# A change to a kernel

A Trainium2 kernel in Tile for eight cores. Each change is traced through the code before it is run; then its result is given, and at the end why.

## The reference

~~~python
import numpy as np
import jax
import jax.numpy as jnp
def _softmax(x, axis=-1):
    return jax.nn.softmax(x, axis=axis)
def _gelu(x):
    return jax.nn.gelu(x, approximate=True)
def _silu(x):
    return jax.nn.silu(x)
def _sigmoid(x):
    return jax.nn.sigmoid(x)
def _layernorm(x, axis=-1, eps=1e-05):
    m = jnp.mean(x, axis=axis, keepdims=True)
    v = jnp.var(x, axis=axis, keepdims=True)
    return (x - m) / jnp.sqrt(v + eps)
def _scatter_add(tgt, idx, src, axis=0):
    return tgt.at[idx].add(src)
def _segment_sum(src, seg, n):
    return jax.ops.segment_sum(src, seg, n)
kernel_name = 'mk_adaln_d1_jaxref_r4_969ac7'
def setup_float32(seed: int=0):
    np.random.seed(seed)
    _w = jnp.asarray
    def _L0_attn_setup():
        import jax, jax.numpy as jnp
        import numpy as np
        HIDDEN = 512
        NUM_HEADS = 16
        HEAD_DIM = HIDDEN // NUM_HEADS
        RANK = 64
        BATCH = 1
        SEQ = 512
        key = jax.random.key(0)
        k1, k2, k3, k4, k5 = jax.random.split(key, 5)
        s_in = 0.02
        return {'hidden_states': jax.random.normal(k1, (BATCH, SEQ, HIDDEN), jnp.float32), 'Wq': jax.random.normal(k2, (RANK, HIDDEN), jnp.float32) * s_in, 'Wk': jax.random.normal(k3, (RANK, HIDDEN), jnp.float32) * s_in, 'Wv': jax.random.normal(k4, (HIDDEN, HIDDEN), jnp.float32) * s_in, 'Wo': jax.random.normal(k5, (HIDDEN, HIDDEN), jnp.float32) * s_in}
    _L0_attn_in = _L0_attn_setup()
    def _L0_ffn_setup():
        import math
        import jax, jax.numpy as jnp
        import numpy as np
        DIM = 512
        RANK = 8
        B, T = (4, 1024)
        def _orthogonal(key, n):
            a = jax.random.normal(key, (n, n), dtype=jnp.float32)
            q, r = jnp.linalg.qr(a)
            q = q * jnp.sign(jnp.diagonal(r))[None, :]
            return q
        key = jax.random.key(0)
        kx, kf = jax.random.split(key)
        x = jax.random.normal(kx, (B, T, DIM), dtype=jnp.float32)
        fkeys = jax.random.split(kf, RANK)
        factors = jnp.stack([_orthogonal(fkeys[r], DIM) * (r + 1) ** (-0.5) for r in range(RANK)])
        bias = jnp.zeros((DIM,), dtype=jnp.float32)
        return {'x': x, 'factors': factors, 'bias': bias}
    _L0_ffn_in = _L0_ffn_setup()
    _L0_c = _w((lambda *s: np.random.randn(*s).astype(np.float32) * 0.05)(4, 512))
    _L0_wmod = _w((lambda *s: np.random.randn(*s).astype(np.float32) * 0.05)(512, 6 * 512) * 512 ** (-0.5))
    _d = {'L0_attn_hidden_states': _L0_attn_in['hidden_states'], 'L0_attn_Wq': _L0_attn_in['Wq'], 'L0_attn_Wk': _L0_attn_in['Wk'], 'L0_attn_Wv': _L0_attn_in['Wv'], 'L0_attn_Wo': _L0_attn_in['Wo'], 'L0_ffn_factors': _L0_ffn_in['factors'], 'L0_ffn_bias': _L0_ffn_in['bias'], 'L0_c': _L0_c, 'L0_wmod': _L0_wmod}
    _x0 = _d['L0_attn_hidden_states']
    _d['L0_attn_hidden_states'] = jax.random.normal(jax.random.fold_in(jax.random.key(0), 1), (4, 1024, 512), dtype=_x0.dtype)
    del _x0
    return _d
def reference_float32(L0_attn_hidden_states, L0_attn_Wq, L0_attn_Wk, L0_attn_Wv, L0_attn_Wo, L0_ffn_factors, L0_ffn_bias, L0_c, L0_wmod):
    def _L0_attn_ref(hidden_states, Wq, Wk, Wv, Wo):
        import jax, jax.numpy as jnp
        import numpy as np
        HIDDEN = 512
        NUM_HEADS = 16
        HEAD_DIM = HIDDEN // NUM_HEADS
        RANK = 64
        BATCH = 1
        SEQ = 512
        b, s, _ = hidden_states.shape
        qf = hidden_states @ Wq.T
        kf = hidden_states @ Wk.T
        head_f = jnp.ones((NUM_HEADS, RANK), hidden_states.dtype)
        scores = jnp.einsum('hr,bir,bjr->bhij', head_f, qf, kf)
        attn = jax.nn.softmax(scores.astype(jnp.float32), axis=-1).astype(hidden_states.dtype)
        v = (hidden_states @ Wv.T).reshape(b, s, NUM_HEADS, HEAD_DIM).transpose(0, 2, 1, 3)
        out = jnp.einsum('bhij,bhjd->bhid', attn, v)
        out = out.transpose(0, 2, 1, 3).reshape(b, s, HIDDEN)
        return out @ Wo.T
    def _L0_ffn_ref(x, factors, bias):
        import math
        import jax, jax.numpy as jnp
        import numpy as np
        DIM = 512
        RANK = 8
        B, T = (4, 1024)
        def _orthogonal(key, n):
            a = jax.random.normal(key, (n, n), dtype=jnp.float32)
            q, r = jnp.linalg.qr(a)
            q = q * jnp.sign(jnp.diagonal(r))[None, :]
            return q
        rank = factors.shape[0]
        mixed = jnp.einsum('btd,rde->bte', x, factors)
        mixed = mixed / math.sqrt(rank) + bias
        return mixed
    x = L0_attn_hidden_states
    mod = (_silu(L0_c) @ L0_wmod).reshape(L0_c.shape[0], 6, 1, -1)
    sa, ca, ga, sb, cb, gb = (mod[:, 0], mod[:, 1], mod[:, 2], mod[:, 3], mod[:, 4], mod[:, 5])
    ga = (2 * (ga >= 0) - 1) * jnp.maximum(jnp.abs(ga), 0.25)
    gb = (2 * (gb >= 0) - 1) * jnp.maximum(jnp.abs(gb), 0.25)
    h = _layernorm(x, axis=-1) * (1 + ca) + sa
    x = x + ga * _L0_attn_ref(h, L0_attn_Wq, L0_attn_Wk, L0_attn_Wv, L0_attn_Wo)
    h = _layernorm(x, axis=-1) * (1 + cb) + sb
    x = x + gb * _L0_ffn_ref(h, L0_ffn_factors, L0_ffn_bias)
    return x
_drawn_inputs = setup_float32
def setup_float32(seed=0):
    import zlib
    import numpy as np
    out = dict(_drawn_inputs(seed))
    spreads = {'L0_ffn_bias': (0.0, 0.877)}
    factors = {'L0_attn_Wq': 7.96, 'L0_attn_Wk': 7.449, 'L0_attn_Wv': 7.243, 'L0_attn_Wo': 7.234}
    for name, (base, spread) in spreads.items():
        noise = np.random.default_rng([zlib.crc32(name.encode()), seed]).standard_normal(out[name].shape)
        drawn = base * np.exp(spread * noise) if base else spread * noise
        out[name] = jnp.asarray(drawn.astype(out[name].dtype))
    for name, factor in factors.items():
        out[name] = (out[name] * factor).astype(out[name].dtype)
    return out
def setup_inputs():
    return {k: jnp.asarray(v).astype(jnp.bfloat16) for k, v in setup_float32(0).items()}
def reference(**inputs):
    out = reference_float32(**{k: v.astype(jnp.float32) for k, v in inputs.items()})
    return jax.tree.map(lambda v: v.astype(jnp.bfloat16), out)
~~~

## The kernel

This version passes the check below.

~~~python
from concourse import bass, mybir
from concourse.libnrt import (
    PhysicalAddress,
    get_dma_mask_from_physical,
    logical_to_physical_core_id,
)
from concourse.kernels.custom_comms.operand import DstId, remote_transfer
from concourse.masks import make_identity
F32 = mybir.dt.float32
BF16 = mybir.dt.bfloat16
F16 = mybir.dt.float16
ALU = mybir.AluOpType
ACTF = mybir.ActivationFunctionType
ET = mybir.EngineType
AX = mybir.AxisListType
P = 128
D = 512
EPS = 1e-5
MAX_SCALE = 64.0
def input_shard_spec():
    cores = ("core_a", "core_b", "hbm")
    return {
        "L0_attn_hidden_states": (("core_a", "core_b"), "hbm", None),
        "L0_attn_Wo": (("core_b", "hbm"), None),
        "L0_ffn_factors": (None, ("core_b", "hbm"), None),
        "L0_wmod": (None, cores),
    }
class Route:
    def __init__(self, arm):
        self.arm = arm
        self.rank = arm.logical % 8
        self.first = arm.logical - self.rank
    def phys(self, rank):
        return logical_to_physical_core_id(self.first + rank, self.arm.node_id_4)
    def mask(self, rank):
        return get_dma_mask_from_physical(self.arm.pa.phys, self.phys(rank))
    def mask_between(self, src, dst):
        return get_dma_mask_from_physical(self.phys(src), self.phys(dst))
    def dst(self, rank):
        pa = PhysicalAddress.from_phys(self.phys(rank))
        return DstId(rid=pa.rid, pnc=pa.pnc)
    def die_masks(self):
        first = self.rank - self.rank % 4
        taken, res = 0, {}
        for k in sorted(
            range(first, first + 4), key=lambda k: (bin(self.mask(k)).count("1"), k)
        ):
            free = self.mask(k) & ~taken
            mine = [e for e in range(16) if free >> e & 1][:4]
            assert len(mine) == 4
            res[k] = sum(1 << e for e in mine)
            taken |= res[k]
        return res
def split(mask, n):
    engines = [e for e in range(16) if mask >> e & 1]
    return [sum(1 << e for e in engines[k::n]) for k in range(n)]
def arms(tc, engines):
    for arm in tc.SwitchCoreId(engines, n=256):
        yield Route(arm)
def kernel(tc, ins, outs):
    nc = tc.nc
    with (
        tc.sbuf_pool(name="const", bufs=1) as cp,
        tc.sbuf_pool(name="work", bufs=2) as wp,
        tc.psum_pool(name="ps", bufs=1) as pp,
        tc.manual_schedule(
            engines={ET.PE, ET.Activation, ET.DVE, ET.Pool, ET.SP}
        ),
    ):
        build(tc, nc, ins, outs[0], cp, wp, pp)
def build(tc, nc, ins, out, cp, wp, pp):
    def ps(tag, shape, dt, name):
        return pp.tile(shape, dt, name=name, tag=tag)
    def sb(shape, dt, name):
        return cp.tile(shape, dt, name=name)
    c_sb = sb([4, D], BF16, "c_sb")
    x_sb = sb([P, 4, D], BF16, "x_sb")
    wm_sb = sb([P, 4, 384], BF16, "wm_sb")
    wqk_sb = sb([P, D], BF16, "wqk_sb")
    wo_sb = sb([P, D], BF16, "wo_sb")
    wv_sb = sb([P, 4, D], BF16, "wv_sb")
    f_sb = sb([P, 8, D], BF16, "f_sb")
    bias_sb = sb([P, D], BF16, "bias_sb")
    x_in = ins["L0_attn_hidden_states"]
    nc.scalar.dma_start(out=c_sb[:], in_=ins["L0_c"][:, :])
    nc.sync.dma_start(out=x_sb[:, 0, :], in_=x_in[0, 0:P, :])
    nc.sync.dma_start(
        out=wm_sb[:], in_=ins["L0_wmod"][:, :].rearrange("(t p) c -> p t c", p=P)
    )
    for t in range(1, 4):
        nc.sync.dma_start(out=x_sb[:, t, :], in_=x_in[0, t * P : (t + 1) * P, :])
    nc.sync.dma_start(out=wqk_sb[0:64, :], in_=ins["L0_attn_Wq"][:, :])
    nc.sync.dma_start(out=wqk_sb[64:128, :], in_=ins["L0_attn_Wk"][:, :])
    nc.sync.dma_start(out=wo_sb[:], in_=ins["L0_attn_Wo"][:, :])
    for h in range(2):
        nc.sync.dma_start(
            out=wv_sb[:, :, h * 256 : (h + 1) * 256],
            in_=ins["L0_attn_Wv"][:, h * 256 : (h + 1) * 256].rearrange("(t p) d -> p t d", p=P),
        )
    id_b = sb([P, P], BF16, "id_b")
    id_h = sb([P, P], F16, "id_h")
    ones_row = sb([1, P], F16, "ones_row")
    ones_col = sb([P, 1], BF16, "ones_col")
    mhalf = sb([P, 4], F32, "mhalf")
    wake = sb([1, 1], F32, "wake")
    make_identity(nc, id_b[:])
    nc.vector.memset(wake[:], 0.0)
    nc.vector.memset(ones_row[:], 1.0)
    nc.vector.memset(ones_col[:], 1.0)
    nc.vector.memset(mhalf[:], -0.5)
    nc.scalar.activation(wake[:], wake[:], ACTF.Exp)
    nc.vector.tensor_copy(id_h[:], id_b[:])
    zeros = sb([P, D], BF16, "zeros")
    nc.vector.memset(zeros[:], 0.0)
    def spin(n):
        idle_ps = ps("x", [P, D], F32, "idle_ps")
        for _ in range(n):
            nc.tensor.matmul(idle_ps[:], lhsT=id_b[:], rhs=zeros[:], start=True, stop=True)
    def load_factors(lo, hi):
        nc.vector.memset(f_sb[0:1, lo:hi, 0:1], 0.0)
        for g in range(lo, hi, 2):
            nc.sync.dma_start(
                out=f_sb[:, g : g + 2, :],
                in_=ins["L0_ffn_factors"][g : g + 2, :, :].rearrange("r d e -> d r e"),
            )
    mrow = sb([1, 3072], F16, "mrow")
    grow = sb([8, 384], BF16, "grow")
    wvo = sb([P, 4, 4, P], BF16, "wvo")
    fsum = sb([P, 4, D], BF16, "fsum")
    ka = [sb([65, D], F16, f"ka{h}") for h in range(2)]
    vp = [sb([P, 4, D], BF16, f"vp{h}") for h in range(2)]
    recv = sb([P, 8, 4, D], BF16, "recv")
    qa = sb([65, D], F16, "qa")
    kb = sb([P, D], F16, "kb")
    q2 = sb([P, D], F16, "q2")
    for h in range(2):
        nc.vector.memset(ka[h][64:65, :], MAX_SCALE)
    shared = [mrow, grow, wvo, fsum, ka[1], kb, vp[1], recv]
    with tc.collective(
        replica_groups=[list(range(8))], shared_outs=[s[:] for s in shared], sems=20
    ) as cc:
        s_mod, s_g, s_f, s_k = cc.sems[0:4]
        s_wvo = cc.sems[4], cc.sems[19]
        s_v = cc.sems[5:8]
        s_o = cc.sems[8:18]
        s_l = cc.sems[18]
        spin(3)
        ct_ps = ps("r", [P, 4, 4], BF16, "ct_ps")
        for t in range(4):
            nc.tensor.transpose(
                ct_ps[:, t, :], c_sb[:, t * P : (t + 1) * P], id_b[0:4, 0:4]
            )
        ce = sb([P, 4, 4], F32, "ce")
        sct = sb([P, 4, 4, 2], BF16, "sct")
        nc.scalar.activation(ce[:], ct_ps[:], ACTF.Exp, scale=-1.0)
        st = sb([P, 4, 6], F32, "st")
        ag = sb([P, 4, 2], F32, "ag")
        rstd = sb([P, 4], F32, "rstd")
        ve = sb([P, 4], F32, "ve")
        xn = sb([P, 4, D], F16, "xn")
        ht = sb([P, 4, D], F16, "ht")
        tps = {}
        def stats(t):
            nc.vector.bn_stats(st[:, t, :], x_sb[:, t, :])
            nc.vector.bn_aggr(ag[:, t, :], st[:, t, :])
        def rsq(sl):
            nc.vector.tensor_scalar_add(ve[:, sl], ag[:, sl, 1], EPS)
            nc.gpsimd.tensor_tensor(
                out=rstd[:, sl], in0=ve[:, sl], in1=mhalf[:, sl], op=ALU.pow
            )
        def norm(t):
            nc.vector.tensor_scalar(
                out=xn[:, t, :], in0=x_sb[:, t, :], scalar1=ag[:, t, 0:1],
                scalar2=rstd[:, t : t + 1], op0=ALU.subtract, op1=ALU.mult,
            )
        def xpose(t):
            h = t // 2
            for n in range(2):
                if (h, n) not in tps:
                    tps[h, n] = ps("oxsy"[2 * h + n], [P, 2, 2, P], F16, f"tp{h}{n}")
            for dt in range(4):
                nc.tensor.transpose(
                    tps[h, dt % 2][:, dt // 2, t % 2, :], xn[:, t, dt * P : (dt + 1) * P], id_h[:]
                )
        stats(0)
        nc.vector.tensor_scalar_add(ce[:], ce[:], 1.0)
        nc.vector.reciprocal(ce[:], ce[:])
        for k in range(2):
            nc.vector.tensor_tensor(out=sct[:, :, :, k], in0=ct_ps[:], in1=ce[:], op=ALU.mult)
        spin(2)
        m_ps = ps("y", [8, 384], F32, "m_ps")
        for t in range(4):
            nc.tensor.matmul(
                m_ps[:], lhsT=sct[:, t, :, :].rearrange("p b k -> p (b k)"),
                rhs=wm_sb[:, t, :], start=t == 0, stop=t == 3,
            )
        spin(2)
        nc.vector.bn_stats(st[:, 1, :], x_sb[:, 1, :])
        nc.vector.bn_stats(st[:, 2, :], x_sb[:, 2, :])
        nc.vector.bn_aggr(ag[:, 1, :], st[:, 1, :])
        rsq(slice(0, 2))
        load_factors(0, 4)
        nc.vector.bn_stats(st[:, 3, :], x_sb[:, 3, :])
        nc.vector.bn_aggr(ag[:, 2, :], st[:, 2, :])
        mv = sb([8, 384], F16, "mv")
        mg = sb([8, 384], BF16, "mg")
        nc.scalar.copy(mv[:], m_ps[:])
        nc.scalar.copy(mg[:], m_ps[:])
        for src, dst, sem, to in (
            (mv, mrow, s_mod, "R S c -> S () (R c)"), (mg, grow, s_g, "R S c -> S R c")
        ):
            inc = cc.remote_dma_broadcast_einops(
                dst[:], src[:], remote_sem=sem, rearrange=to
            )
            cc.wait_inc(sem, inc, acquire=[dst[:]])
        nc.vector.bn_aggr(ag[:, 3, :], st[:, 3, :])
        rsq(slice(2, 4))
        wot = sb([P, 4, P], BF16, "wot")
        wot_ps = ps("s", [P, 4, P], BF16, "wot_ps")
        for ft in range(4):
            nc.tensor.transpose(wot_ps[:, ft, :], wo_sb[:, ft * P : (ft + 1) * P], id_b[:])
        nc.scalar.copy(wot[:], wot_ps[:])
        wqkt = sb([P, 4, P], BF16, "wqkt")
        wq_ps = ps("r", [P, 4, P], BF16, "wq_ps")
        for t in range(4):
            nc.tensor.transpose(wq_ps[:, t, :], wqk_sb[:, t * P : (t + 1) * P], id_b[:])
        nc.scalar.copy(wqkt[:], wq_ps[:])
        norm(0)
        norm(1)
        def send(pairs, local=None):
            for rt in arms(tc, [ET.Pool]):
                for to, src, dsts, sem in pairs:
                    if to == "die":
                        masks = rt.die_masks().items()
                    else:
                        peer = rt.rank ^ 1
                        masks = [(peer, m) for m in split(rt.mask(peer), len(dsts))]
                        assert sum(bin(m).count("1") for _, m in masks) == 16
                    cc.remote_dma_fused(
                        [
                            remote_transfer(
                                dst_ids=[rt.dst(k)], dma_engine_mask=m, remote_sem=sem.sem,
                                src=src, dst=dsts[n % len(dsts)](rt),
                            )
                            for n, (k, m) in enumerate(masks)
                        ],
                        local_sem=local,
                    )
        wvo_my = sb([P, 4, P], BF16, "wvo_my")
        def fuse(h, tag):
            w_ps = ps(tag, [P, 2, P], F32, f"wvo_ps{h}")
            for k in range(2):
                dt = h * 2 + k
                for ft in range(4):
                    nc.tensor.matmul(
                        w_ps[:, k, :], lhsT=wv_sb[:, ft, dt * P : (dt + 1) * P],
                        rhs=wot[:, ft, :], start=ft == 0, stop=ft == 3,
                    )
            dts = slice(h * 2, h * 2 + 2)
            nc.scalar.copy(wvo_my[:, dts, :], w_ps[:])
            send([("die", wvo_my[:, dts, :], [lambda rt: wvo[:, rt.rank % 4, dts, :]], s_wvo[h])], s_l)
            cc.wait_inc(s_wvo[h], 16, acquire=[wvo[:, :, dts, :]])
        one = ones_row[0:1, 0:1]
        mc_ps = ps("r", [P, 4, 4], F32, "mc_ps")
        def columns(k, ch, row, unit):
            for t in range(4):
                o = ch * D + t * P
                nc.tensor.matmul(
                    mc_ps[:, k, t : t + 1], lhsT=row[0:1, o : o + P], rhs=unit,
                    start=True, stop=True,
                )
        fuse(0, "y")
        xpose(0)
        load_factors(4, 8)
        norm(2)
        norm(3)
        xpose(1)
        fuse(1, "t")
        columns(0, 1, mrow, one)
        columns(1, 0, mrow, one)
        xpose(2)
        xpose(3)
        gs = sb([8, 384], BF16, "gs")
        ga = sb([8, 384], BF16, "ga")
        nc.vector.tensor_scalar(
            out=gs[:], in0=grow[:], scalar1=0.0, scalar2=-0.5, op0=ALU.is_ge, op1=ALU.add
        )
        nc.gpsimd.tensor_tensor(out=ga[:], in0=grow[:], in1=gs[:], op=ALU.mult)
        mcol = sb([P, 4, 4], F32, "mcol")
        nc.vector.tensor_scalar_add(mcol[:, 0, :], mc_ps[:, 0, :], 1.0)
        nc.vector.tensor_copy(mcol[:, 1, :], mc_ps[:, 1, :])
        def mod(dt, h):
            nc.vector.tensor_scalar(
                out=ht[:, dt, h * 256 : (h + 1) * 256], in0=tps[h, dt % 2][:, dt // 2, :, :],
                scalar1=mcol[:, 0, dt : dt + 1], scalar2=mcol[:, 1, dt : dt + 1],
                op0=ALU.mult, op1=ALU.add,
            )
        def mod_act(dt, h):
            nc.scalar.activation(
                ht[:, dt, h * 256 : (h + 1) * 256], tps[h, dt % 2][:, dt // 2, :, :],
                ACTF.Identity, bias=mcol[:, 1, dt : dt + 1], scale=mcol[:, 0, dt : dt + 1],
            )
        qk_ps = [ps(tag, [P, 256], F32, f"qk_ps{tag}") for tag in ("t", "o")]
        def queries(h, dts):
            for n, dt in enumerate(dts):
                nc.tensor.matmul(
                    qk_ps[h][:], lhsT=wqkt[:, dt, :], rhs=ht[:, dt, h * 256 : (h + 1) * 256],
                    start=n == 0, stop=n == 3,
                )
        mod(0, 0)
        mod_act(1, 0)
        mod(2, 0)
        mod_act(3, 0)
        nc.vector.tensor_scalar(
            out=ga[:], in0=ga[:], scalar1=0.125, scalar2=4.0, op0=ALU.max, op1=ALU.mult
        )
        nc.vector.tensor_tensor(out=ga[:], in0=ga[:], in1=gs[:], op=ALU.mult)
        mod_act(1, 1)
        mod(0, 1)
        mod_act(3, 1)
        mod(2, 1)
        queries(0, (0, 1, 2, 3))
        columns(2, 4, mrow, one)
        columns(3, 3, mrow, one)
        queries(1, (1, 0, 3, 2))
        g_bc = [sb([P, D], BF16, f"g_bc{k}") for k in range(2)]
        def evac(eng, dst, lo, h, to=0):
            o, a = dst[to : to + 64, h * 256 : (h + 1) * 256], qk_ps[h][lo : lo + 64, :]
            if eng is nc.scalar:
                eng.copy(o, a)
            else:
                eng.tensor_copy(o, a)
        def gate_rows(k, ch):
            first = ch * D // 384
            cut = 384 * (first + 1) - ch * D
            nc.sync.dma_start(
                out=g_bc[k][:, 0:cut],
                in_=ga[first : first + 1, 384 - cut :].unsqueeze(1).to_broadcast([1, P, cut]),
            )
            nc.sync.dma_start(
                out=g_bc[k][:, cut:],
                in_=ga[first + 1 : first + 2, 0 : D - cut].unsqueeze(1).to_broadcast([1, P, D - cut]),
            )
        gate_rows(0, 2)
        f_my = sb([P, D], BF16, "f_my")
        f4 = sb([P, 4, D], F16, "f4")
        f2 = sb([P, 2, D], F16, "f2")
        def add(out_ap, a, b, eng=nc.vector):
            eng.tensor_tensor(out=out_ap, in0=a, in1=b, op=ALU.add)
        add(f4[:, 0, :], f_sb[:, 0, :], f_sb[:, 2, :], nc.gpsimd)
        add(f4[:, 1, :], f_sb[:, 1, :], f_sb[:, 3, :], nc.gpsimd)
        evac(nc.scalar, ka[0], 64, 0)
        evac(nc.vector, ka[0], 64, 1)
        evac(nc.scalar, qa, 0, 0)
        evac(nc.scalar, q2, 0, 0, 64)
        send(
            [
                (
                    "peer", ka[0][0:64, :],
                    [lambda rt: ka[1][0:64, :], lambda rt: kb[64:128, :]], s_k,
                ),
            ]
        )
        cc.wait_inc(s_k, 16, acquire=[ka[1][0:64, :], kb[64:128, :]])
        gate_rows(1, 5)
        nc.vector.memset(bias_sb[0:1, 0:1], 0.0)
        nc.sync.dma_start(
            out=bias_sb[:], in_=ins["L0_ffn_bias"][:].unsqueeze(0).to_broadcast([P, D])
        )
        evac(nc.scalar, qa, 0, 1)
        evac(nc.scalar, q2, 0, 1, 64)
        cbsb = sb([P, 4, P], F16, "cbsb")
        def cb_rows():
            nc.gpsimd.tensor_scalar(
                out=cbsb[:, :, 0:64], in0=mcol[:, 2, :].unsqueeze(2).to_broadcast([P, 4, 64]),
                scalar1=1.0 / D, scalar2=None, op0=ALU.mult,
            )
            nc.gpsimd.tensor_copy(
                cbsb[:, :, 64:128], mcol[:, 3, :].unsqueeze(2).to_broadcast([P, 4, 64])
            )
        add(f4[:, 2:4, :], f4[:, 0:2, :], f_sb[:, 4:6, :])
        for k, plus in ((2, 1.0), (3, 0.0)):
            nc.vector.tensor_scalar(
                out=mcol[:, k, :], in0=mc_ps[:, k, :], scalar1=plus, scalar2=8.0 ** -0.5,
                op0=ALU.add, op1=ALU.mult,
            )
        v_t = {}
        def project(t, dts=range(4)):
            if t not in v_t:
                v_t[t] = ps("xyor"[t], [P, 4, P], F32, f"v_ps{t}")
            for dt in dts:
                nc.tensor.matmul(
                    v_t[t][:], lhsT=ht[:, dt, t * P : (t + 1) * P], rhs=wvo[:, :, dt, :],
                    start=dt == 0, stop=dt == 3,
                )
        def values(t):
            if t not in v_t:
                project(t)
            nc.vector.tensor_tensor(
                out=vp[0][:, t, :], in0=v_t[t][:].rearrange("p a b -> p (a b)"), in1=g_bc[0][:],
                op=ALU.mult,
            )
        def send_values(lo, hi, sem):
            send([("peer", vp[0][:, lo:hi, :], [lambda rt: vp[1][:, lo:hi, :]], sem)], s_l)
            cc.wait_inc(sem, 16, acquire=[vp[1][:, lo:hi, :]])
        s_t = {}
        nms, pts, o_t, r_t, x2s, x2bs, rs2s, h2s = {}, {}, {}, {}, {}, {}, {}, {}
        def scores(i):
            s_ps = ps("sttt"[i], [P, 2, D], F32, f"s_ps{i}")
            for h, (q, k, rows) in enumerate(
                ((qa, ka[0], slice(0, 64)), (q2, kb, slice(64, 128)))
            ):
                nc.tensor.matmul(
                    s_ps[:, h, :], lhsT=q[rows, i * P : (i + 1) * P], rhs=k[rows, :],
                    start=True, stop=True,
                )
            s_t[i] = s_ps
        def row_max(i):
            nm = nms[i] = wp.tile([P, 1], BF16, name="nm")
            nc.vector.tensor_reduce(
                out=nm[:], in_=s_t[i][:], axis=AX.XY, op=ALU.max, negate=True
            )
        def shift(i):
            rows = ps("toox"[i], [P, P], F32, f"shift_ps{i}")
            nc.tensor.matmul(
                rows[:], lhsT=nms[i][:].to_broadcast([P, P]), rhs=id_b[:], start=True, stop=True
            )
            nc.scalar.mul(qa[64:65, i * P : (i + 1) * P], rows[0:1, :], 1.0 / MAX_SCALE)
        t_t, rinvs = {}, {}
        def probs(i, jts=range(8), tag="s"):
            if i not in pts:
                pts[i] = wp.tile([P, 8, P], BF16, name="pt")
            t_ps = ps(tag, [P, len(jts), P], F32, f"t_ps{i}_{jts[0]}")
            t_t.update({(i, jt): (t_ps, k) for k, jt in enumerate(jts)})
            for k, jt in enumerate(jts):
                nc.tensor.matmul(
                    t_ps[:, k, :], lhsT=ka[jt // 4][:, (jt % 4) * P : (jt % 4 + 1) * P],
                    rhs=qa[:, i * P : (i + 1) * P], start=True, stop=True,
                )
        def exps(i, jts=range(8)):
            lo, hi = jts[0], jts[-1] + 1
            t_ps, k = t_t[i, lo]
            nc.scalar.activation(
                pts[i][:, lo:hi, :], t_ps[:, k : k + hi - lo, :], ACTF.Exp
            )
        sums = {}
        def row_sum(i):
            e = wp.tile([P, 2, D], BF16, name="e")
            sums[i] = wp.tile([P, 1], F32, name="rsum")[:]
            nc.scalar.activation(
                e[:], s_t[i][:], ACTF.Exp, bias=nms[i][:], accum_out=sums[i]
            )
        def row_sum_pe(i):
            r_ps = ps("yox"[i], [P, 1], F32, f"r_ps{i}")
            for jt in range(8):
                nc.tensor.matmul(
                    r_ps[:], lhsT=pts[i][:, jt, :], rhs=ones_col[:], start=jt == 0, stop=jt == 7
                )
            sums[i] = r_ps[:]
        def row_inv(i):
            rinvs[i] = wp.tile([P, 1], F32, name="rinv")
            nc.vector.reciprocal(rinvs[i][:], sums[i])
        def attend(i, jts, cols=None):
            if (i, cols) not in o_t:
                tag = "oy"[cols] if i == 2 else "rs"[cols] if i == 3 else "xr"[i]
                o_t[i, cols] = ps(tag, [P, D], F32, f"o_ps{i}_{cols}")
            sl = slice(0, D) if cols is None else slice(cols * 256, cols * 256 + 256)
            for jt in jts:
                nc.tensor.matmul(
                    o_t[i, cols][:, sl], lhsT=pts[i][:, jt, :], rhs=vp[jt // 4][:, jt % 4, sl],
                    start=jt == 0, stop=jt == 7,
                )
        def resid(i, cols=None):
            sl = slice(0, D) if cols is None else slice(cols * 256, cols * 256 + 256)
            if i not in x2s:
                x2s[i] = wp.tile([P, D], F16, name="x2", bufs=3)
            nc.vector.scalar_tensor_tensor(
                out=x2s[i][:, sl], in0=o_t[i, cols][:, sl], scalar=rinvs[i][:],
                in1=x_sb[:, i, sl], op0=ALU.mult, op1=ALU.add,
            )
        st2s, ag2s = {}, {}
        def half_stats(i, h):
            if i not in st2s:
                st2s[i] = wp.tile([P, 2, 6], F32, name="st2")
            nc.vector.bn_stats(st2s[i][:, h, :], x2s[i][:, h * 256 : (h + 1) * 256])
        def full_stats(i):
            st2s[i] = wp.tile([P, 1, 6], F32, name="st1")
            nc.vector.bn_stats(st2s[i][:, 0, :], x2s[i][:])
        def add_eps(i):
            nc.vector.tensor_scalar_add(st2s[i][:, 0, 2:3], st2s[i][:, 0, 2:3], D * EPS)
        def aggregate(i):
            ag2s[i] = wp.tile([P, 2], F32, name="ag2")
            nc.vector.bn_aggr(ag2s[i][:], st2s[i][:])
        def inv_std(i):
            rs2s[i] = wp.tile([P, 1], F32, name="rs2")
            nc.gpsimd.tensor_tensor(
                out=rs2s[i][:], in0=ag2s[i][:, 1:2], in1=mhalf[:, 0:1], op=ALU.pow
            )
        def rest(i, cols=slice(0, D)):
            if i not in x2bs:
                x2bs[i] = wp.tile([P, D], F32, name="x2b", bufs=3)
            nc.gpsimd.tensor_tensor(
                out=x2bs[i][:, cols], in0=x2s[i][:, cols], in1=b1_bc[:, cols], op=ALU.add
            )
        t2s = {}
        def turn(i, dts=range(4), tag="x"):
            t2 = ps(tag, [P, 4, P], F16, f"t2_{i}_{dts[0]}")
            if i not in h2s:
                h2s[i] = wp.tile([P, 4, P], F16, name="h2")
            lo, hi = dts[0], dts[-1] + 1
            for dt in dts:
                nc.tensor.transpose(t2[:, dt, :], x2s[i][:, dt * P : (dt + 1) * P], id_h[:])
            t2s[i, lo] = t2
        def copy_turned(i, dts=range(4)):
            lo, hi = dts[0], dts[-1] + 1
            nc.scalar.copy(h2s[i][:, lo:hi, :], t2s[i, lo][:, lo:hi, :])
        outr = out[:, :, :].rearrange("b (h t p) d -> (b h) t p d", h=2, t=4)
        def mix(i, y, dts, cols=slice(0, D)):
            for dt in dts:
                nc.tensor.matmul(
                    y[:, cols], lhsT=h2s[i][:, dt, :], rhs=fc[:, dt, cols],
                    start=dt == 0, stop=dt == 3,
                )
        def finish(i, y, cols=slice(0, D)):
            nc.vector.scalar_tensor_tensor(
                out=recv[:, 0, i, cols], in0=y[:, cols], scalar=rs2s[i][:],
                in1=x2bs[i][:, cols], op0=ALU.mult, op1=ALU.add,
            )
        def gather(i, parts, local=None, after=None):
            for rt in arms(tc, [ET.Pool]):
                for cols, sems in parts if rt.rank else ():
                    sem = sems[rt.rank // 4 if len(sems) == 2 else 0]
                    cc.remote_dma_fused(
                        [
                            remote_transfer(
                                dst_ids=[rt.dst(0)], dma_engine_mask=rt.mask(0),
                                remote_sem=sem.sem, src=recv[:, 0, i, cols],
                                dst=recv[:, rt.rank, i, cols],
                            )
                        ],
                        local_sem=local,
                    )
                if after:
                    sem, many, srcs = after
                    n = 16 * many
                    if rt.rank:
                        srcs = srcs + [recv[:, 0, 2, :]]
                        n += bin(rt.mask(0)).count("1")
                    cc.wait_inc(sem, n, acquire_for_writing=srcs, block_collective=True)
        def store(pieces):
            for rt in arms(tc, [ET.Pool, ET.SP]):
                for i, cols, sem, lo, hi in () if rt.rank else pieces:
                    first = max(lo, 1)
                    n = sum(bin(rt.mask_between(s, 0)).count("1") for s in range(first, hi))
                    if n:
                        cc.wait_inc(sem, n, acquire=[recv[:, first:hi, i, cols]])
                    nc.sync.dma_start(
                        out=outr[lo:hi, i, :, cols].rearrange("r p d -> p r d"),
                        in_=recv[:, lo:hi, i, cols],
                    )
        full, left, right = slice(0, D), slice(0, 256), slice(256, D)
        fs = sb([P, 4, D], BF16, "fs")
        fg = sb([P, 4, D], BF16, "fg")
        fc = sb([P, 4, D], BF16, "fc")
        cm = sb([P, D], BF16, "cm")
        bb = sb([P, D], F32, "bb")
        bg = sb([P, D], F32, "bg")
        b1_bc = sb([P, D], F32, "b1_bc")
        def gain(t):
            eng = nc.gpsimd if t == 3 else nc.vector
            eng.tensor_scalar(
                out=fs[:, t, :], in0=fg[:, t, :], scalar1=mcol[:, 2, t : t + 1],
                scalar2=None, op0=ALU.mult,
            )
        def centre(t):
            nc.vector.tensor_tensor(
                out=fc[:, t : t + 2, :], in0=fs[:, t : t + 2, :],
                in1=cm[:].unsqueeze(1).to_broadcast([P, 2, D]), op=ALU.subtract,
            )
        for dts in ((0,), (1,)):
            project(0, dts)
            project(1, dts)
        project(0, (2,))
        scores(0)
        row_max(0)
        add(f2[:], f4[:, 2:4, :], f_sb[:, 6:8, :])
        add(f_my[:], f2[:, 0, :], f2[:, 1, :], nc.gpsimd)
        send([("die", f_my[:], [lambda rt: fsum[:, rt.rank % 4, :]], s_f)], s_l)
        cc.wait_inc(s_f, 16, acquire=[fsum[:]])
        cb_rows()
        project(1, (2,))
        project(0, (3,))
        project(1, (3,))
        values(0)
        project(2, (0, 1, 2))
        shift(0)
        project(2, (3,))
        project(3, (0, 1))
        probs(0)
        for jts in (range(4), range(4, 8)):
            exps(0, jts)
        values(1)
        send_values(0, 2, s_v[0])
        scores(1)
        project(3, (2, 3))
        values(2)
        send_values(2, 3, s_v[1])
        row_max(1)
        attend(0, (0, 1, 2))
        nc.gpsimd.tensor_tensor(out=bg[:], in0=bias_sb[:], in1=g_bc[1][:], op=ALU.mult)
        values(3)
        send_values(3, 4, s_v[2])
        row_sum_pe(0)
        row_inv(0)
        nc.vector.tensor_tensor(
            out=fg[:], in0=fsum[:], in1=g_bc[1][:].unsqueeze(1).to_broadcast([P, 4, D]),
            op=ALU.mult,
        )
        attend(0, (4, 5))
        shift(1)
        attend(0, (6, 3))
        probs(1)
        exps(1)
        scores(2)
        for t in (3, 0, 1, 2):
            gain(t)
        row_max(2)
        cm_ps = ps("y", [P, D], F32, "cm_ps")
        for t in range(4):
            nc.tensor.matmul(
                cm_ps[:], lhsT=cbsb[:, t, :], rhs=fg[:, t, :], start=t == 0, stop=t == 3
            )
        nc.scalar.copy(bb[0:64, :], cm_ps[64:128, :])
        nc.scalar.copy(bb[64:128, :], cm_ps[64:128, :])
        attend(0, (7,))
        resid(0)
        nc.gpsimd.tensor_tensor(out=b1_bc[:], in0=bb[:], in1=bg[:], op=ALU.add)
        attend(1, range(3))
        shift(2)
        nc.scalar.copy(cm[0:64, :], cm_ps[0:64, :])
        nc.scalar.copy(cm[64:128, :], cm_ps[0:64, :])
        attend(1, (3,))
        probs(2)
        turn(0)
        copy_turned(0)
        attend(1, range(4, 8))
        row_sum_pe(1)
        exps(2)
        full_stats(0)
        add_eps(0)
        aggregate(0)
        rest(0)
        inv_std(0)
        centre(0)
        centre(2)
        y_0 = ps("y", [P, D], F32, "y_0")
        mix(0, y_0, range(4))
        row_inv(1)
        resid(1)
        finish(0, y_0)
        gather(0, [(full, s_o[0:2])])
        scores(3)
        row_sum_pe(2)
        full_stats(1)
        row_inv(2)
        rest(1)
        attend(2, range(2), 0)
        turn(1, tag="r")
        copy_turned(1)
        add_eps(1)
        aggregate(1)
        inv_std(1)
        attend(2, range(2, 8), 0)
        row_max(3)
        resid(2, 0)
        rest(2, left)
        y_1 = ps("r", [P, D], F32, "y_1")
        mix(1, y_1, range(4))
        attend(2, range(3), 1)
        shift(3)
        finish(1, y_1)
        gather(1, [(full, s_o[2:4])])
        store(
            [
                (0, full, None, 0, 1), (0, full, s_o[0], 1, 4), (0, full, s_o[1], 4, 8),
                (1, full, None, 0, 1),
            ]
        )
        attend(2, range(3, 8), 1)
        turn(2, range(0, 2), "x")
        copy_turned(2, range(0, 2))
        resid(2, 1)
        rest(2, right)
        half_stats(2, 0)
        probs(3, range(4))
        exps(3, range(4))
        probs(3, range(4, 8), "o")
        turn(2, range(2, 4), "y")
        copy_turned(2, range(2, 4))
        exps(3, range(4, 8))
        half_stats(2, 1)
        add_eps(2)
        aggregate(2)
        inv_std(2)
        row_sum(3)
        y_2 = ps("x", [P, D], F32, "y_2")
        mix(2, y_2, range(4))
        attend(3, range(8), 0)
        finish(2, y_2)
        row_inv(3)
        resid(3, 0)
        gather(2, [(full, s_o[4:6])], s_l)
        store([(1, full, s_o[2], 1, 4), (1, full, s_o[3], 4, 8), (2, full, None, 0, 1)])
        rest(3, left)
        attend(3, range(8), 1)
        turn(3, range(0, 2))
        copy_turned(3, range(0, 2))
        half_stats(3, 0)
        resid(3, 1)
        rest(3, right)
        add_eps(3)
        half_stats(3, 1)
        aggregate(3)
        inv_std(3)
        y_l = ps("t", [P, D], F32, "y_l")
        y_r = ps("o", [P, D], F32, "y_r")
        turn(3, range(2, 4), "r")
        copy_turned(3, range(2, 4))
        mix(3, y_l[:], range(0, 2), left)
        mix(3, y_r[:], range(0, 2), right)
        mix(3, y_l[:], range(2, 4), left)
        mix(3, y_r[:], range(2, 4), right)
        finish(3, y_l[:], left)
        finish(3, y_r[:], right)
        gather(
            3, [(left, s_o[6:8]), (right, s_o[8:10])], after=(s_l, 6, [wvo_my[:], f_my[:], vp[0][:]])
        )
        store(
            [
                (2, full, s_o[4], 1, 4), (2, full, s_o[5], 4, 8), (3, full, None, 0, 1),
                (3, left, s_o[6], 1, 4), (3, left, s_o[7], 4, 8),
                (3, right, s_o[8], 1, 4), (3, right, s_o[9], 4, 8),
            ]
        )
~~~

## The check

Each version is built for the chip and then run in the instruction-level simulator with its race detector on. The run must end, and the outputs must be finite and agree with the reference within bounds. A version can fail by a data race, a semaphore race, a deadlock, NaN or inf, wrong values, a read of memory that it has not written, or a refusal by the build. The simulator fills memory that was never written with NaN and refuses most reads of bytes that still belong to an earlier tile. Tile gives a tile its slot at its first write; tiles of one tag take their slots in the order in which the code first writes them, while other ready work may be reordered; a deadlock over slots is found when the kernel is built.

## Change 1, to the kernel above

~~~diff
--- before.py
+++ after.py
@@ -175,12 +175,17 @@
             )
         def xpose(t):
             h = t // 2
-            for n in range(2):
-                if (h, n) not in tps:
-                    tps[h, n] = ps("oxsy"[2 * h + n], [P, 2, 2, P], F16, f"tp{h}{n}")
+            if t % 2 == 0:
+                if h == 0:
+                    tp = [ps(k, [P, 2, 2, P], F16, f"tp{k}") for k in "ox"]
+                    where = (tp[0], 0), (tp[1], 0), (tp[0], 1), (tp[1], 1)
+                else:
+                    tp = [ps("s", [P, 4, 2, P], F16, "tps"), ps("y", [P, 1, 2, P], F16, "tpy")]
+                    where = (tp[0], 0), (tp[1], 0), (tp[0], 1), (tp[0], 2)
+                tps.update({(h, dt): tile[:, k, :, :] for dt, (tile, k) in enumerate(where)})
             for dt in range(4):
                 nc.tensor.transpose(
-                    tps[h, dt % 2][:, dt // 2, t % 2, :], xn[:, t, dt * P : (dt + 1) * P], id_h[:]
+                    tps[h, dt][:, t % 2, :], xn[:, t, dt * P : (dt + 1) * P], id_h[:]
                 )
         stats(0)
         nc.vector.tensor_scalar_add(ce[:], ce[:], 1.0)
@@ -270,12 +275,12 @@
                     start=True, stop=True,
                 )
         fuse(0, "y")
-        xpose(0)
         load_factors(4, 8)
         norm(2)
         norm(3)
+        fuse(1, "t")
+        xpose(0)
         xpose(1)
-        fuse(1, "t")
         columns(0, 1, mrow, one)
         columns(1, 0, mrow, one)
         xpose(2)
@@ -285,19 +290,19 @@
         nc.vector.tensor_scalar(
             out=gs[:], in0=grow[:], scalar1=0.0, scalar2=-0.5, op0=ALU.is_ge, op1=ALU.add
         )
-        nc.gpsimd.tensor_tensor(out=ga[:], in0=grow[:], in1=gs[:], op=ALU.mult)
+        nc.vector.tensor_tensor(out=ga[:], in0=grow[:], in1=gs[:], op=ALU.mult)
         mcol = sb([P, 4, 4], F32, "mcol")
         nc.vector.tensor_scalar_add(mcol[:, 0, :], mc_ps[:, 0, :], 1.0)
         nc.vector.tensor_copy(mcol[:, 1, :], mc_ps[:, 1, :])
         def mod(dt, h):
             nc.vector.tensor_scalar(
-                out=ht[:, dt, h * 256 : (h + 1) * 256], in0=tps[h, dt % 2][:, dt // 2, :, :],
+                out=ht[:, dt, h * 256 : (h + 1) * 256], in0=tps[h, dt],
                 scalar1=mcol[:, 0, dt : dt + 1], scalar2=mcol[:, 1, dt : dt + 1],
                 op0=ALU.mult, op1=ALU.add,
             )
         def mod_act(dt, h):
             nc.scalar.activation(
-                ht[:, dt, h * 256 : (h + 1) * 256], tps[h, dt % 2][:, dt // 2, :, :],
+                ht[:, dt, h * 256 : (h + 1) * 256], tps[h, dt],
                 ACTF.Identity, bias=mcol[:, 1, dt : dt + 1], scale=mcol[:, 0, dt : dt + 1],
             )
         qk_ps = [ps(tag, [P, 256], F32, f"qk_ps{tag}") for tag in ("t", "o")]
@@ -311,18 +316,17 @@
         mod_act(1, 0)
         mod(2, 0)
         mod_act(3, 0)
+        mod_act(1, 1)
+        mod(0, 1)
+        mod(2, 1)
+        mod(3, 1)
         nc.vector.tensor_scalar(
             out=ga[:], in0=ga[:], scalar1=0.125, scalar2=4.0, op0=ALU.max, op1=ALU.mult
         )
-        nc.vector.tensor_tensor(out=ga[:], in0=ga[:], in1=gs[:], op=ALU.mult)
-        mod_act(1, 1)
-        mod(0, 1)
-        mod_act(3, 1)
-        mod(2, 1)
         queries(0, (0, 1, 2, 3))
         columns(2, 4, mrow, one)
         columns(3, 3, mrow, one)
-        queries(1, (1, 0, 3, 2))
+        queries(1, (0, 1, 2, 3))
         g_bc = [sb([P, D], BF16, f"g_bc{k}") for k in range(2)]
         def evac(eng, dst, lo, h, to=0):
             o, a = dst[to : to + 64, h * 256 : (h + 1) * 256], qk_ps[h][lo : lo + 64, :]
@@ -351,6 +355,7 @@
         add(f4[:, 1, :], f_sb[:, 1, :], f_sb[:, 3, :], nc.gpsimd)
         evac(nc.scalar, ka[0], 64, 0)
         evac(nc.vector, ka[0], 64, 1)
+        nc.vector.tensor_tensor(out=ga[:], in0=ga[:], in1=gs[:], op=ALU.mult)
         evac(nc.scalar, qa, 0, 0)
         evac(nc.scalar, q2, 0, 0, 64)
         send(
~~~

### Trace

1. The diff, hunk by hunk.
 - `xpose`: the PSUM tiles of tags `s`, `y` get new shapes. `tps` is now keyed `(h, dt)` and holds access patterns.
 - Order: `xpose(0)` moves behind `norm(2)`, `norm(3)` and `fuse(1, "t")`, and `fuse(1, "t")` moves ahead of `xpose(1)`.
 - The first product into `ga` (`grow` times `gs`) goes from `nc.gpsimd` to `nc.vector`. `mod` and `mod_act` read `tps[h, dt]`.
 - Mods of half 1: `mod_act(3, 1)` becomes `mod(3, 1)`. The max/×4 step on `ga` comes after them, and the last product on `ga` leaves this place. `queries(1, ...)` uses order 0, 1, 2, 3.
 - The last product `ga = ga * gs` reappears after `evac(nc.vector, ka[0], 64, 1)`.

2. Do the new tiles fit their slots?
 - `[P, 2, 2, P]` F16 is 2·2·128·2 = 1024 bytes per partition. `[P, 4, 2, P]` is 2048, one bank. `[P, 1, 2, P]` is 512.
 - Tag `s` already holds `s_ps` of 2·512·4 = 4096 bytes, so no slot grows.

3. Are the indices consistent between writer and reader?
 - h=0: dt 0 → `o` block 0, dt 1 → `x` block 0, dt 2 → `o` block 1, dt 3 → `x` block 1.
 - h=1: dt 0 → `s` block 0, dt 1 → `y` block 0, dt 2 → `s` block 1, dt 3 → `s` block 2.
 - `tile[:, k, :, :]` is `[P, 2, P]`, and `[:, t % 2, :]` picks a `[P, 128]` run.
 - First trip, t=0: half 0 is written for all four dt. t=1 fills half 1 of the same entries because the dictionary is only updated at even t. t=2 makes the new tiles, and t=3 fills their second halves.
 - Each read of `tps[h, dt]` covers exactly the two written halves. Block 3 of `s` is never written and never read.
 - The access pattern is taken before the first write, but the slot is bound at the transpose. `sums[i] = wp.tile(...)[:]` has the same form, and slicing an access pattern is what `mix(3, y_l[:], ...)` does through `y[:, cols]`.

4. Can two engines meet in one PSUM bank?
 - h=0: `o` is read by `mod(0,0)` and `mod(2,0)`, both on VectorE. `x` is read by `mod_act(1,0)` and `mod_act(3,0)`, both on ScalarE.
 - h=1: `s` is read by `mod(0,1)`, `mod(2,1)` and `mod(3,1)`, all VectorE. `y` is read by `mod_act(1,1)` alone.
 - No bank has two reading engines; moving dt 3 of half 1 to VectorE keeps that so. The transposes are ordered before the reads by tile dependencies on the same tiles. The Trainium skill's PSUM page requires such ordering by bank and quadrant between engines, and it holds here.

5. Does the new order of first writes close a cycle over slots?
 - `t`: `wvo_ps1`, then `qk_pst`. `o`: `tpo`, then `qk_pso`, whose first write waits for `mod(0,0)` and `mod(2,0)`. `y`: `m_ps`, `wvo_ps0`, `tpy`, `v_ps1`. `s`: `wot_ps`, `tps`. `x`: `idle_ps`, `tpx`, `v_ps0`.
 - `xpose(2)` writes `y` after the ScalarE copy in `fuse(0)`, which depends only on earlier TensorE work.
 - `xpose(0)` needs `norm(0)`, which is traced before `fuse(0)`. `fuse(1)` needs `wot` and `wv_sb`, both earlier. Every wait points backwards.

6. Does moving `fuse(1)` disturb its semaphores? Its send raises `s_wvo[1]`, and the wait of 16 travels with it inside `fuse`. On Pool the send of `fuse(0)` still precedes that of `fuse(1)`, so `s_l` sees the same sequence. Closed.

7. Is the first product legal on VectorE? `grow`, `gs` and `ga` are `[8, 384]` BF16 in SBUF, all starting at partition 0, so both inputs share a quadrant. `grow` is acquired by `cc.wait_inc(s_g, ...)` before `gs` reads it on VectorE. Nothing is lost by leaving Pool.

8. Does `queries(1, (0, 1, 2, 3))` start and stop correctly? `start=n == 0` falls on dt 0 and `stop=n == 3` on dt 3. All four `ht[:, dt, 256:512]` blocks have a writer: 0, 2 and 3 by `mod`, 1 by `mod_act(1, 1)`.

9. Who reads `ga` between its steps?
 - Old order: ga = grow·gs, ga = max(ga, 0.125)·4, ga = ga·gs, and after them `gate_rows(0, 2)`.
 - New order in the text: ga = grow·gs; the mods; max/×4; the queries; the definitions; `gate_rows(0, 2)`; the two Pool adds into `f4`; `evac(nc.scalar, ka[0], 64, 0)`; `evac(nc.vector, ka[0], 64, 1)`; only then ga = ga·gs.
 - The call `gate_rows(0, 2)` stands directly before `f_my = sb(...)` and is untouched by any hunk. Does the DMA then pick up the unfinished value?

10. Numbers.
 - For ch = 2: first = 1024 // 384 = 2, cut = 384·3 − 1024 = 128. The DMAs read `ga[2:3, 256:]` and `ga[3:4, 0:384]` into `g_bc[0]`.
 - At that point ga holds 4·max(|g|/2, 0.125) = 2·max(|g|, 0.25). With |g| below 0.25, the value is +0.5.
 - The missing factor is gs = ±0.5, which would give ±0.25. The reference gate is (±1)·max(|ga|, 0.25).
 - So `g_bc[0]` is twice the gate, and the sign is lost wherever g < 0.

11. Could the dependency tracking give the DMA the later value, or leave a race? Dependencies follow trace order: the DMA reads after the max/×4 write, and the later product is a write after that read, so VectorE waits for the DMA. That is ordered and free of a race or cycle: SP depends on a VectorE step already issued before the product. The stale value is therefore delivered on every schedule.

12. Does the error reach the output? `values(t)` multiplies the projection by `g_bc[0]` into `vp[0]`, which is also sent to the peer as `vp[1]`. `attend` and `resid` then add the attention term doubled and without its sign. `gate_rows(1, 5)` comes after the product, so the second gate is right. Nothing later corrects `g_bc[0]`, and everything stays finite.

13. Weighing. The re-packing of the transposes, the bank split, the slot order and the `fuse` move all close. The one fault is certain: `gate_rows(0, 2)` is traced before `nc.vector.tensor_tensor(out=ga[:], in0=ga[:], in1=gs[:], op=ALU.mult)`. No build refusal, race or hang is met before it. The forecast is a run that ends with finite outputs whose attention residual has a doubled, unsigned gate, far from the reference.

Verdict before the run: it gives wrong values (chance of passing: 3 in 100).

### Result

The version gave wrong values.

~~~text
AssertionError: relative error 2.056641e+00 > 2e-2
assert 2.0566409030285886 < 0.02
~~~

## Trying a fix

Steps 9 to 12 of the trace found this fault. The relative error 2.056641e+00 against 2e-2 fits `g_bc[0]` filled from `ga` before its product with `gs`: doubled and unsigned. The call `gate_rows(0, 2)` has to follow that product, which can keep its new place.

~~~diff
--- before.py
+++ after.py
@@ -346,5 +346,4 @@
                 in_=ga[first + 1 : first + 2, 0 : D - cut].unsqueeze(1).to_broadcast([1, P, D - cut]),
             )
-        gate_rows(0, 2)
         f_my = sb([P, D], BF16, "f_my")
         f4 = sb([P, 4, D], F16, "f4")
@@ -357,4 +356,5 @@
         evac(nc.vector, ka[0], 64, 1)
         nc.vector.tensor_tensor(out=ga[:], in0=ga[:], in1=gs[:], op=ALU.mult)
+        gate_rows(0, 2)
         evac(nc.scalar, qa, 0, 0)
         evac(nc.scalar, q2, 0, 0, 64)
~~~

Both DMAs of `gate_rows(0, 2)` now read `ga` after all three steps, so `g_bc[0]` gets the signed gate. They stay ahead of `gate_rows(1, 5)` on SP and of `values(0)`, the first reader of `g_bc[0]`. No tile, slot or semaphore count changes, and VectorE needs nothing from SP for the product. The remaining risk is a second fault in the repacked transposes that the wrong gate hid; the trace closed those points. Chance of passing: 94 in 100.

The patched version passed the check.

The pass confirms that the signed gate reaches `g_bc[0]`; the patched version was not run on a chip. The patch cures the fault and keeps all of change 1. The first gate's DMAs now wait for the product, which stands on VectorE behind its key copy into `ka[0]`; they do not wait for ScalarE's key copy. Putting the product back above the call should also mend it, at the price of that part of the change (not run). The repacked transposes passed only together with the rest.

## Why change 1 failed

Tile derives dependencies from the order in which the code traces accesses: a DMA gets the value of the last write traced before it, and a write traced later waits for that read. Before the change, all three steps on `ga` were traced ahead of `gate_rows(0, 2)`, so no intermediate value was ever read by a DMA. A chip would be harmed as well, since the program itself orders the early read before the product (not run).

The trace in hindsight. Steps 9 to 11 decided it: the untouched call is placed before the moved product, the half-finished gate is worked out in numbers, and trace order shows that the stale value arrives on every schedule. The recount of steps 9 and 10 agrees. The patched version keeps the repacked transposes, the moved `fuse(1, "t")` and the VectorE product, so its pass supports steps 2 to 8 as far as the check reaches.

To carry over. When a change moves one step of an in-place chain on a buffer, find every read of that buffer between the old and the new place, calls of helpers such as `gate_rows` included, and work out which intermediate value each now gets.
